# A change to a kernel

A Trainium2 kernel in raw Bass. Each change is traced through the code before it is run; then its result is given, and at the end why.

## The inputs

From the reference program:

~~~python
kernel_name = 'mk_perceiver_d2_seqx_r2_0c2e60'
~~~

The reference program's inputs, by name, type and shape:

~~~text
x: float32 [4, 128, 512]
ctx_1024: float32 [4, 2048, 512]
L0_xattn_Wq: float32 [512, 512]
L0_xattn_bq: float32 [512]
L0_xattn_Wk: float32 [512, 512]
L0_xattn_bk: float32 [512]
L0_xattn_Wv: float32 [512, 512]
L0_xattn_bv: float32 [512]
L0_xattn_Wo: float32 [512, 512]
L0_xattn_bo: float32 [512]
L0_attn_W_in: float32 [2320, 512]
L0_attn_conv_w: float32 [1280, 4]
L0_attn_conv_b: float32 [1280]
L0_attn_dt_bias: float32 [16]
L0_attn_A_log: float32 [16]
L0_attn_D_param: float32 [16]
L0_attn_norm_w: float32 [1024]
L0_attn_W_out: float32 [512, 1024]
L0_ffn_gate_w: float32 [8, 512]
L0_ffn_gate_b: float32 [8]
L0_ffn_expert_bias: float32 [8]
L0_ffn_w1: float32 [8, 512, 2048]
L0_ffn_b1: float32 [8, 2048]
L0_ffn_w2: float32 [8, 2048, 512]
L0_ffn_b2: float32 [8, 512]
L1_xattn_w_q: float32 [512, 512]
L1_xattn_b_q: float32 [512]
L1_xattn_w_kv: float32 [512, 1024]
L1_xattn_b_kv: float32 [1024]
L1_xattn_w_out: float32 [512, 512]
L1_xattn_b_out: float32 [512]
L1_attn_Wq: float32 [512, 512]
L1_attn_bq: float32 [512]
L1_attn_Wk: float32 [512, 512]
L1_attn_bk: float32 [512]
L1_attn_Wv: float32 [512, 512]
L1_attn_bv: float32 [512]
L1_attn_Wo: float32 [512, 512]
L1_attn_bo: float32 [512]
L1_ffn_gate_w: float32 [8, 512]
L1_ffn_w_gate: float32 [8, 256, 512]
L1_ffn_w_up: float32 [8, 256, 512]
L1_ffn_w_down: float32 [8, 512, 256]
~~~

## The kernel

This version passes the check below. Parts that the changes do not touch are left out, as marked.

~~~python
from contextlib import ExitStack
import math
import concourse.bass as bass
from concourse import mybir
F32 = mybir.dt.float32
ALU = mybir.AluOpType
ACT = mybir.ActivationFunctionType
AX = mybir.AxisListType
P = 128
B = 4
T = B * P
D = 512
KD = D // P
Z = 2048
ZB = 512
NZB = Z // ZB
ZC = Z // P
H = 16
DK = D // H
G = H // 4
# ... lines 21 to 27 left out
FQ = FF // 4
# ... lines 29 to 37 left out
for _name, _w in (("bq0", 4), ("bk0", 4), ("bq1", 4), ("bk1", 4), ("bv1x", 4), ("bq2", 4), ("bk2", 4),
# ... lines 39 to 72 left out
    def wait_read(self, eng, key):
        eng.wait_ge(self.read[self.reader[key]], self.count[key])
    def signal(self, key):
        return self.read[self.reader[key]]
def build(nc, a, out):
    ctx = ExitStack()
    with ctx:
        def sb(name, shape):
            return ctx.enter_context(nc.sbuf_tensor(name, shape, F32))
        def sem(name):
            return ctx.enter_context(nc.semaphore(name))
        F32R = mybir.dt.float32r
        def overlay(name, at, shape, dt=F32):
            size = 4 * math.prod(shape[1:])
            assert at + size <= OVERLAY, name
            return nc.alloc_sbuf_tensor_at(name, shape, dt, offset=overlay_at + at)
        X = sb("X", [P, B, D])
        xn = sb("xn", [P, B, D])
        cols = sb("cols", [P, NCOL])
        bv0 = sb("bv0", [P, D])
        heads_of = sb("heads_of", [P, 4])
        ident = sb("ident", [P, P])
        ramp8 = sb("ramp8", [P, E])
        stats = sb("stats", [P, B, 6])
        mv = sb("mv", [P, B, 2])
        small = sb("small", [P, 8, B])
        gat = sb("gat", [P, 6, B * E])
        topv = sb("topv", [P, 4, B])
        onehot = sb("onehot", [P, B, E])
        csum_blk = sb("csum_blk", [P, B * NZB, KD])
        csum = sb("csum", [P, KD, B])
        negmax = sb("negmax", [P, 2, 4])
        rsum = sb("rsum", [P, 2, 4, 2])
        osum = sb("osum", [P, 3, 4])
# ... lines 107 to 112 stand in the diff
        sb("fence", [P, (OVERLAY + 32) // 4])
# ... lines 114 to 121 stand in the diff
        wq0 = overlay("wq0", 124 * KB, [P, KD, D])
        probs = overlay("probs", 132 * KB, [P, Z])
        probsT = overlay("probsT", 140 * KB, [P, 4, 4, P])
        w_hi = overlay("w_hi", 148 * KB, [P, 2, KD, D], F32R)
        w_lo = overlay("w_lo", 164 * KB, [P, 2, KD, D], F32R)
        q_hi = overlay("q_hi", 180 * KB, [P, 4, P], F32R)
        q_lo = overlay("q_lo", 182 * KB, [P, 4, P], F32R)
        ARENA = 136 * 256
        arena = overlay("arena", 0, [P, ARENA])
        xnT = overlay("xnT", 136 * KB, [P, KD, T])
        rows = overlay("rows", 144 * KB, [P, NROW])
        dts = overlay("dts", 171 * KB, [P, 10, B * H])
        causal = overlay("causal", 174 * KB, [P, 4, P])
        upper = overlay("upper", 176 * KB, [P, P])
        later = overlay("later", 177 * KB, [P, P])
        count = overlay("count", 178 * KB, [P, P])
        ones = overlay("ones", 178 * KB + 512, [P, P])
        own = overlay("own", 179 * KB, [P, 8])
        route = overlay("route", 180 * KB, [P, 8, 2 * E])
        rank = overlay("rank", 181 * KB, [P, 2, B, E])
        slot = overlay("slot", 182 * KB, [P, B])
        expert = overlay("expert", 182 * KB + 64, [P, 4])
        expert_int = overlay("expert_int", 182 * KB + 96, [P, 4], mybir.dt.int32)
        def part(at, *shape, dt_p=P):
            n = math.prod(shape)
            assert at * 512 + n <= ARENA, (at, shape)
            v = arena[0:dt_p, at * 512:at * 512 + n]
# ... lines 149 to 171 left out
        w1q = [overlay(f"w1q{n}", 4 * n * (KD * FQ + 8), [P, KD * FQ + 4])[:] for n in range(NW)]
        w2q = [part(at, 4, D) for at in (27, 31, 56, 60)]
# ... lines 174 to 176 left out
        put = overlay("put", 40 * 2 * KB, [P, T], F32R)
        y_hi = overlay("y_hi", 41 * 2 * KB, [P, D], F32R)
        y_lo = overlay("y_lo", 46 * 2 * KB, [P, D], F32R)
# ... lines 180 to 183 left out
        wqA, wkA, wvA, woA, ctx_head = (part(at, KD, D) for at in (17, 21, 48, 52, 64))
# ... lines 185 to 194 left out
        wg = [part(at, KD, I1) for at in (17, 48)]
        wu = [part(at, KD, I1) for at in (19, 50)]
        wd = [part(at, IB, D) for at in (21, 52)]
        sgF = part(25, IB, P)
        huF = part(26, IB, P)
        ps = ctx.enter_context(nc.psum_tensor("ps", [P, 8, 512], F32))
        def col(name, i=0):
            return cols[:, COL[name][0] + i:COL[name][0] + i + 1]
# ... lines 203 to 209 left out
        dve_step = sem("dve_step")
        var_ready = [sem(f"var_ready{n}") for n in range(6)]
        rstd_guess = [sem(f"rstd_guess{n}") for n in range(6)]
        xn_ready = [sem(f"xn_ready{n}") for n in range(6)]
        s1 = [sem("s1_ready"), sem("s1_act"), sem("s1_dve")]
        s2 = [sem("s2_ready"), sem("s2_act"), sem("s2_dve")]
        s3 = [sem("s3_ready"), sem("s3_act"), sem("s3_dve")]
        ctx_loaded = [sem(f"ctx_loaded{j}") for j in range(NZB)]
        ctx_split = sem("ctx_split")
        ctx_summed = sem("ctx_summed")
        w_loaded = sem("w_loaded")
        w_split = sem("w_split")
        masks_made = sem("masks_made")
# ... lines 223 to 229 stand in the diff
        kv_hi = sem("kv_hi")
        kv_read = sem("kv_read")
        scores_ready = sem("scores_ready")
        max_part = sem("max_part")
        max_ready = sem("max_ready")
        probs_ready = sem("probs_ready")
        turned = sem("turned")
        probsT_read = {"act": sem("probsT_act"), "dve": sem("probsT_dve")}
        pv_done = sem("pv_done")
        norm_step = sem("norm_step")
        o_written = sem("o_written")
        wo0_loaded = sem("wo0_loaded")
        rows_loaded = sem("rows_loaded")
# ... lines 243 to 294 left out
        plan1 = turn_plan("n0") + [(("q0", m), "dve") for m in range(G)]
        tiles1 = Tiles(s1, plan1)
# ... lines 297 to 332 left out
        QSCALE = 1.0 / math.sqrt(DK)
# ... lines 334 to 337 left out
        PROLOGUE = NZB + ZC // 2
# ... lines 339 to 341 left out
        block = ctx.enter_context(nc.Block())
        @block.sync
        def _(sp):
            def wait_in_loop(semaphore, value):
                sp.wait_ge(semaphore, value)
                sp.sem_inc(sp_waited, 1)
            sp.dma_start(X[:], a["x"].rearrange("b p d -> p b d")).then_inc(x_loaded, 16)
            sp.dma_start(cols[:], a["cols"]).then_inc(consts_loaded, 16)
            sp.dma_start(bv0[:], a["bv0"]).then_inc(consts_loaded, 16)
            sp.dma_start(wq0[:], a["wq0"]).then_inc(w0_loaded, 16)
            sp.dma_start(w_raw[:], a["w_kv0"]).then_inc(w_loaded, 16)
            for j in range(NZB):
                sp.dma_start(ctx_raw[:, j], a["ctxT"][0, j]).then_inc(ctx_loaded[j], 16)
            with sp.Fori(0, B - 1) as b:
                for j in range(NZB):
                    wait_in_loop(kv_tile, b * 2 * H + (PROLOGUE + tiles_before(8 + j) + 1))
# ... lines 358 to 363 stand in the diff
            sp.wait_ge(o_written, B * G + 2)
            sp.dma_start(rows[:], a["rows"]).then_inc(rows_loaded, 16)
            def quarter_loads(e, q):
                sp.dma_start(w1q[q], a["w1"][bass.ds(e, 1), q].rearrange("o p f -> (o p) f"))\
                  .then_inc(w1_loaded[q], 16)
                sp.dma_start(w2q[q], a["w2"][bass.ds(e, 1), q].rearrange("o p k f -> (o p) k f"))\
                  .then_inc(w2_loaded[q], 16)
            sp.wait_ge(gated_ready, B)
            for q in range(4):
                quarter_loads(0, q)
            sp.wait_ge(tiles2.read["dve"], tiles2.count[("mo", B - 1)])
            sp.dma_start(b2, a["b2"]).then_inc(b2_loaded, 16)
            for dst, src in ((ctx_head, "ctx_head"), (wqA, "wqA"), (wkA, "wkA"), (wvA, "wvA"), (woA, "woA")):
                sp.dma_start(dst, a[src]).then_inc(wD_loaded, 16)
# ... lines 378 to 382 left out
            with sp.Fori(1, E) as t:
                tile_loads(t, t)
            sp.wait_ge(experts_known[0], 1)
            with sp.Fori(E, TILES) as t:
                tile_loads(t, sp.value_load(expert_int[0:1, bass.ds(t - E, 1)], min_val=0, max_val=E - 1))
            sp.wait_ge(h_written, 4 * TILES + 4)
            for dst, src in ((wqB, "wqB"), (wkB, "wkB"), (wvB, "wvB"), (woB, "woB")):
                sp.dma_start(dst, a[src]).then_inc(wE_loaded, 16)
            sp.wait_ge(tiles3.ready, tiles3.number[("o3", B - 1)] + 1)
            def small_loads(n, e):
                for dst, src in ((wg[n], "wg"), (wu[n], "wu"), (wd[n], "wd")):
                    sp.dma_start(dst, a[src][bass.ds(e, 1)].rearrange("o p k f -> (o p) k f"))\
                      .then_inc(wF_loaded[n], 16)
            with sp.Fori(0, E // 2) as i:
# ... lines 397 to 399 left out
            sp.wait_ge(experts_known[1], 1)
            for t in range(E, TILES):
                sp.wait_ge(down_done, t + 1)
                small_loads(t % 2, sp.value_load(expert_int[0:1, t - E:t - E + 1], min_val=0, max_val=E - 1))
            sp.wait_ge(y_added, 2 * B)
            sp.dma_start(out.rearrange("b p d -> p b d"), X[:]).then_inc(stored, 16)
            sp.wait_ge(stored, 16)
        @block.gpsimd
        def _(pool):
# ... lines 409 to 411 left out
                pool.affine_select(out=m, in_=m, compare_op=keep, fill=fill, base=0, pattern=pattern,
                                   channel_multiplier=channel).then_inc(made, 1)
            near_diagonal(ident[:], 0.0, ALU.not_equal, 1.0, [[-1, P]], 1, consts_made, 1)
            pool.iota(ramp8[:], [[-1, E]], base=E, channel_multiplier=0, allow_small_or_imprecise_dtypes=True)\
                .then_inc(consts_made, 1)
            pool.memset(heads_of[:], 0.0).then_inc(consts_made, 1)
            for r in range(4):
                pool.wait_ge(consts_made, 4 + r)
                pool.memset(heads_of[r * DK:(r + 1) * DK, r:r + 1], 1.0).then_inc(consts_made, 1)
            pool.wait_ge(consts_made, 8)
            def split_context(m, n):
                j, k = n // 2, slice(n % 2 * 2, n % 2 * 2 + 2)
                pool.wait_ge(ctx_hi_made, m + 1)
# ... lines 425 to 462 stand in the diff
            near_diagonal(causal[:], 0.0, ALU.is_gt, -MASK, [[0, 4], [-1, P]], 1, masks_made, 5)
            pool.memset(ones[:], 1.0).then_inc(masks_made, 1)
            pool.iota(count[:], [[1, P]], base=0, channel_multiplier=0, allow_small_or_imprecise_dtypes=True)\
                .then_inc(masks_made, 1)
            pool.iota(own[:], [[0, 8]], base=0, channel_multiplier=1, allow_small_or_imprecise_dtypes=True)\
                .then_inc(masks_made, 1)
            pool.wait_ge(tiles2.ready, tiles2.number[("o0", B - 1)] + 1)
            pool.memset(pre.rearrange("p m (b t) -> p m b t", b=B)[:, :, :, 0:TAPS - 1], 0.0)\
                .then_inc(pad_zero, 1)
            for st in ("3", "4"):
                tiles3.wait_read(pool, ("q" + st, G - 1))
                for n in range(4 * B):
                    b, r = n // 4, n % 4
                    if n >= 3:
                        tiles3.wait_ready(pool, ("s" + st, (n - 3) // 4, (n - 3) % 4))
                    pool.tensor_tensor(q_own[:, n % 3], qT[:, :, b * P:(b + 1) * P],
                                       heads_of[:, r:r + 1].unsqueeze(2).to_broadcast([P, G, P]), ALU.mult)\
                        .then_inc(q_own_ready, 1)
        @block.scalar
        def _(act):
# ... lines 483 to 489 left out
                step(act.activation(small[:, 1], small[:, 0], ACT.Ln))
                act.activation(small[:, 1], small[:, 1], ACT.Exp, scale=-0.5).then_inc(rstd_guess[n], 1)
            def turn_read(tiles, st, dst):
                for b in range(B):
                    turn_read_one(tiles, st, dst, b)
            def turn_read_one(tiles, st, dst, b):
                tiles.wait_ready(act, (st, "turn", b))
                act.activation(dst[:, :, b * P:(b + 1) * P],
                               ps[:, tiles.bank((st, "turn", b))].rearrange("p (k t) -> p k t", k=KD),
                               ACT.Copy).then_inc(tiles.read["act"], 1)
            rstd_start(0)
            act.wait_ge(w_loaded, 16)
            for n in range(2):
# ... lines 503 to 512 stand in the diff
                for c in range(2):
                    act.activation(probs[:, c * 1024:(c + 1) * 1024],
                                   ps[:, 2 * c:2 * c + 2].rearrange("p a z -> p (a z)"), ACT.Exp,
                                   bias=negmax[:, i % 2, 0:1], accum_out=rsum[:, (i // 4) % 2, i % 4, c:c + 1])\
                       .then_inc(probs_ready, 1)
            def probs_read(s, q):
                act.wait_ge(turned, 4 * s + (q + 1 + 4))
                act.activation(probsT[:, q], ps[:, 4].rearrange("p (c q) -> p c q", c=4), ACT.Copy)\
                   .then_inc(probsT_read["act"], 1)
            def context_rounded(batch, n):
                j, k = n // 2, slice(n % 2 * 2, n % 2 * 2 + 2)
                act.wait_ge(ctx_loaded[j], batch * 16 + 16)
                act.activation(ctx_hi[:, j, k], ctx_raw[:, j, k], ACT.Copy)\
                   .then_inc(ctx_hi_made, 1)
            def head(s, i, tile, b=None, before=True, scores=True, project=True, more_context=True):
# ... lines 528 to 534 stand in the diff
                    probs_read(s - 1, 2)
                if scores:
                    exps(s, i)
                if more_context and 9 <= i <= 12:
                    context_rounded(b + 1, 2 * (i - 9))
# ... lines 540 to 546 stand in the diff
                    head(b * H + i, i, b * 2 * H + (PROLOGUE + tiles_before(i)), b)
            for i in range(1, H + 1):
                head((B - 1) * H + i, i, (B - 1) * 2 * H + PROLOGUE + tiles_before(i), scores=i < H, project=i < H - G,
                     more_context=False)
            turn_read(tiles2, "a0", xnT)
            rstd_start(1)
            turn_read(tiles2, "n1", xnT)
            act.wait_ge(pad_zero, 1)
            preb = pre.rearrange("p m (b t) -> p m b t", b=B)
            def conv_sigmoid(m):
                act.wait_ge(conv_acc, m + 1)
                if m >= 4:
                    act.wait_ge(conv_ready, m - 3)
                act.activation(sig[:, m % 4], conv[:, m], ACT.Sigmoid).then_inc(conv_sig, 1)
            for m in range(CB):
                tiles2.wait_ready(act, ("xbc", m))
                act.activation(preb[:, m, :, TAPS - 1:], ps[:, tiles2.bank(("xbc", m))].rearrange("p (b t) -> p b t", b=B),
                               ACT.Copy).then_inc(tiles2.read["act"], 1)
# ... lines 565 to 580 left out
            for b in range(B):
                for f in range(2):
                    tiles2.wait_ready(act, ("xt", b, f))
                    act.activation(xtok[:, b, f * 512:(f + 1) * 512], ps[:, tiles2.bank(("xt", b, f))],
                                   ACT.Copy).then_inc(tiles2.read["act"], 1)
# ... lines 586 to 594 left out
            act.sem_inc(sq_ready, 1)
# ... lines 596 to 598 left out
            for b in range(B):
                for f in range(2):
                    tiles2.wait_ready(act, ("gturn", b, f))
                    act.activation(gT[:, 4 * f:4 * f + 4, b * P:(b + 1) * P],
                                   ps[:, tiles2.bank(("gturn", b, f))].rearrange("p (k t) -> p k t", k=4),
                                   ACT.Copy).then_inc(tiles2.read["act"], 1)
# ... lines 605 to 607 left out
            act.activation(onehotT, ps[0:E, tiles2.bank("oneT")], ACT.Copy).then_inc(tiles2.read["act"], 1)
            def tile_tokens(l, t):
                act.wait_ge(gathered[l], t + 1)
                act.activation(xg, ps[:, 3].rearrange("p (k s) -> p k s", k=KD), ACT.Copy).then_inc(xg_ready[l], 1)
            tile_tokens(0, 0)
            with act.Fori(0, TILES) as t:
                for q in range(4):
                    act.wait_ge(h_quarter, t * 4 + q + 1)
                    act.wait_ge(quarter_done, t * 4 + q + 3)
                    for m in range(4):
                        ins = act.activation(hT[q % 2][:, m], ps[:, q % 2, m * P:(m + 1) * P], ACT.Relu,
                                             bias=w1q[q][:, KD * FQ + m:KD * FQ + m + 1])
                    ins.then_inc(h_written, 1)
                tile_tokens(0, t + 1)
            def small_attention(st, norm, kbias, wait_w):
                rstd_start(norm)
                turn_read(tiles3, "n" + st, xnT)
                for m in range(G):
                    tiles3.wait_ready(act, ("k" + st, m))
                    act.activation(kT[:, m], ps[:, tiles3.bank(("k" + st, m))], ACT.Identity,
                                   bias=col(kbias, m)).then_inc(tiles3.read["act"], 1)
                if st == "3":
                    tiles3.wait_ready(act, "row0")
                    for m in range(G):
                        ins = act.activation(row0v[:, m], ps[:, tiles3.bank("row0"), m * B:(m + 1) * B],
                                             ACT.Identity, bias=col("bv1x", m), scale=1.0 / Z)
                    ins.then_inc(tiles3.read["act"], 1)
                base = 0 if st == "3" else B * G
                for scored, turned_, _ in attention_steps():
                    for b, r in scored:
# ... lines 638 to 643 left out
                        if st == "3":
                            if r == 0 and b >= 2:
                                tiles3.wait_read(act, ("pv3", b - 2, 0))
                            for g in range(G):
                                h = 4 * g + r
                                ins = act.activation(pr[:, n % 4, g * P:(g + 1) * P], sc[:, n % 4, g * P:(g + 1) * P],
                                                     ACT.Exp, bias=row_max[:, 1, n % 4, g:g + 1],
                                                     accum_out=sums[:, b % 2, 0, h:h + 1])
                            ins.then_inc(sm_exp, 1)
                        else:
                            bank = tiles3.bank(("s4", b, r))
                            for g in range(G):
                                ins = act.activation(pr[:, n % 4, g * P:(g + 1) * P], ps[:, bank, g * P:(g + 1) * P],
                                                     ACT.Exp, bias=row_max[:, 1, n % 4, g:g + 1])
                            ins.then_inc(tiles3.read["act"], 1)
                    for b, r in turned_:
# ... lines 660 to 662 left out
                        act.activation(prT[:, r], ps[:, tiles3.bank(("t" + st, b, r))], ACT.Copy)\
                           .then_inc(tiles3.read["act"], 1)
                for b in range(B):
                    turn_read_one(tiles3, "a" + st, xnT, b)
                    if st == "3":
                        tiles3.wait_read(act, ("a3", "turn", b))
                        act.activation(xnT[:, :, b * P:b * P + 1], row0v[:, :, b:b + 1], ACT.Copy)\
# ... lines 670 to 689 left out
        def _(dve):
# ... lines 691 to 703 left out
            def layernorm(n, with_stats=True):
# ... lines 705 to 714 left out
                for b in range(B):
                    dve.tensor_scalar(xn[:, b], X[:, b], mv[:, b, 0:1], small[:, 1, b:b + 1],
                                      ALU.subtract, ALU.mult).then_inc(xn_ready[n], 1)
            def add_output(tiles, st, bias=None):
                if bias is not None:
                    for b in range(B):
                        ins = dve.tensor_tensor(X[:, b], X[:, b], row(bias), ALU.add)
# ... lines 722 to 728 left out
                        dve.bn_stats(stats[:, b - 1], X[:, b - 1])
                tiles.wait_read(dve, (st, B - 1))
                step(dve.bn_stats(stats[:, B - 1], X[:, B - 1]))
            dve.wait_ge(consts_made, 8)
            dve.wait_ge(x_loaded, 16)
            layernorm(0)
            for n in range(2):
                dve.wait_ge(w_hi_made, n + 1)
                dve.tensor_tensor(w_lo[:, n], w_raw[:, n], w_hi[:, n].bitcast(F32), ALU.subtract).then_inc(w_split, 1)
            dve.wait_ge(consts_loaded, 32)
            for m in range(G):
                tiles1.wait_ready(dve, ("q0", m))
                dve.tensor_scalar(xn[:, :, m * P:(m + 1) * P],
# ... lines 742 to 752 stand in the diff
                                  bv0[:, pair * 2 * P:(pair + 1) * 2 * P].unsqueeze(1).to_broadcast([P, 2, 2 * P]),
                                  ALU.add).then_inc(kv_read, 1)
            def context_sum(batch, n):
                j, k = n // 2, slice(n % 2 * 2, n % 2 * 2 + 2)
                dve.wait_ge(ctx_loaded[j], batch * 16 + 16)
                dst = csum_blk[:, j, k] if isinstance(batch, int) else \
                    csum_blk[:, bass.ds(batch * NZB + j, 1), k].rearrange("p o k -> p (o k)")
                dve.tensor_reduce(dst, ctx_raw[:, j, k], AX.X, ALU.add).then_inc(ctx_summed, 1)
            def maxima(s, i):
                for c in range(2):
                    dve.wait_ge(scores_ready, 2 * s + c + 1)
                    ins = dve.tensor_reduce(negmax[:, i % 2, 1 + c:2 + c], ps[:, 2 * c:2 * c + 2], AX.XY, ALU.max)
                ins.then_inc(max_part, 1)
# ... lines 766 to 772 left out
            def group_output(n, g, batch):
                def own(ins, k):
                    ins.then_inc(norm_step, 1)
                    dve.wait_ge(norm_step, n * 3 + k)
                dve.wait_ge(pv_done, n * 4 + 4)
                own(dve.tensor_tensor(osum[:, 0], rsum[:, g % 2, :, 0], rsum[:, g % 2, :, 1], ALU.add), 1)
                own(dve.tensor_scalar(osum[:, 1], osum[:, 0], 1e-10, None, ALU.add), 2)
                own(dve.reciprocal(osum[:, 2], osum[:, 1]), 3)
                dst = xn[:, batch, g * P:(g + 1) * P] if isinstance(batch, int) else \
                    xn[:, bass.ds(batch, 1), g * P:(g + 1) * P].rearrange("p o t -> p (o t)")
                dve.tensor_tensor(dst.rearrange("p (h d) -> p h d", h=4),
                                  ps[:, 6, g % 2 * P:(g % 2 + 1) * P].rearrange("p (h d) -> p h d", h=4),
                                  osum[:, 2].unsqueeze(2).to_broadcast([P, 4, DK]), ALU.mult).then_inc(o_written, 1)
            def head(s, i, tile, b=None, before=True, scores=True, project=True, values=True, more_context=True):
                if scores:
                    maxima(s, i)
# ... lines 789 to 799 stand in the diff
                    for k, v in enumerate(value_tiles(i)[0]):
# ... lines 801 to 810 stand in the diff
            with dve.Fori(0, B - 1) as b:
                for i in range(1, H + 1):
                    head(b * H + i, i, b * 2 * H + (PROLOGUE + tiles_before(i)), b)
            for i in range(1, H + 1):
                head((B - 1) * H + i, i, (B - 1) * 2 * H + PROLOGUE + tiles_before(i), B - 1, scores=i < H,
                     project=i < H - G, values=i < 8, more_context=False)
            dve.wait_ge(rows_loaded, 16)
            dve.wait_ge(masks_made, 9)
            add_output(tiles2, "o0", "bo0")
            layernorm(1, with_stats=False)
            preb = pre.rearrange("p m (b t) -> p m b t", b=B)
            def silu(m):
                dve.wait_ge(conv_sig, m + 1)
                dve.tensor_tensor(conv[:, m], conv[:, m], sig[:, m % 4], ALU.mult).then_inc(conv_ready, 1)
            for m in range(CB):
                cm = conv[:, m].rearrange("p (b t) -> p b t", b=B)
                tiles2.wait_read(dve, ("xbc", m))
                step(dve.tensor_scalar(cm, preb[:, m, :, 0:P], col("conv_w", m * TAPS), col("conv_b", m),
                                       ALU.mult, ALU.add))
                for k in range(1, TAPS):
                    ins = dve.scalar_tensor_tensor(cm, preb[:, m, :, k:k + P], col("conv_w", m * TAPS + k), cm,
# ... lines 832 to 865 left out
            for b in range(B):
                tiles2.wait_read(dve, ("xt", b, 1))
                dve.tensor_tensor(dtx[:, b].rearrange("p (h d) -> p h d", h=H),
                                  xtok[:, b].rearrange("p (h d) -> p h d", h=H),
                                  dts[:, 8, b * H:(b + 1) * H].unsqueeze(2).to_broadcast([P, H, HD]),
# ... lines 871 to 878 left out
            def segments(n):
# ... lines 880 to 883 left out
                dve.tensor_tensor(seg[:, n % 4].rearrange("p (h j) -> p h j", h=4),
                                  later[:].unsqueeze(1).to_broadcast([P, 4, P]),
                                  dts[:, 9, o:o + 4].unsqueeze(2).to_broadcast([P, 4, P]),
                                  ALU.mult).then_inc(seg_ready, 1)
            def weights(n):
# ... lines 889 to 891 left out
                dve.tensor_tensor(d4, d4, GT[:, b].unsqueeze(1).to_broadcast([P, 4, P]), ALU.mult)\
# ... lines 893 to 895 left out
            for b in range(B):
# ... lines 897 to 900 left out
                for f in range(2):
                    o = slice(f * 512, (f + 1) * 512)
# ... lines 903 to 916 left out
            def gating(tiles, st, bias):
                for b in range(B):
                    tiles.wait_ready(dve, (st, b))
                    o = slice(b * E, (b + 1) * E)
                    src = ps[:, tiles.bank((st, b)), 0:E]
                    if bias:
# ... lines 923 to 927 left out
                if bias:
                    for b in range(B):
                        o = slice(b * E, (b + 1) * E)
# ... lines 931 to 935 left out
                step(dve.tensor_tensor(view(2), view(0), topv[:, 0].unsqueeze(2).to_broadcast([P, B, E]),
                                       ALU.is_equal))
                step(dve.tensor_tensor(view(3), view(2), ramp8[:].unsqueeze(1).to_broadcast([P, B, E]), ALU.mult))
                step(dve.tensor_reduce(topv[:, 2], view(3), AX.X, ALU.max))
                step(dve.tensor_tensor(view(1), view(3), topv[:, 2].unsqueeze(2).to_broadcast([P, B, E]),
                                       ALU.is_equal))
            gating(tiles2, "gate0", True)
            def route_tokens(tiles, l):
# ... lines 944 to 947 left out
                def by_batch(v):
                    return v.unsqueeze(1).to_broadcast([P, B, E])
# ... lines 950 to 956 left out
                for at, d in ((2, 1), (3, 2), (2, 4)):
                    step(dve.tensor_tensor(route[:, 5 - at, E:2 * E], route[:, at, E:2 * E],
                                           route[:, at, E - d:2 * E - d], ALU.add))
                upto = route[:, 3, E:2 * E]
                v = route[:, 5:5 + MORE, 0:E]
                step(dve.tensor_tensor(v, upto.unsqueeze(1).to_broadcast([P, MORE, E]),
                                       count[:, 0:MORE].unsqueeze(2).to_broadcast([P, MORE, E]), ALU.is_le))
# ... lines 964 to 966 left out
                step(dve.tensor_tensor(jump, upto, extra, ALU.subtract))
# ... lines 968 to 970 left out
                step(dve.tensor_tensor(rank[:, 0], rank[:, 0], by_batch(ramp8[:]), ALU.subtract))
# ... lines 972 to 977 left out
                dve.tensor_tensor(slot_diag, ident[:].unsqueeze(1).to_broadcast([P, B, P]),
                                  slot[:].unsqueeze(2).to_broadcast([P, B, P]), ALU.mult).then_inc(diag_ready[l], 1)
# ... lines 980 to 985 left out
            def put_tile(l):
                dve.tensor_scalar(put[:], slot_row, own[:, 0:1], None, ALU.is_equal).then_inc(put_ready[l], 1)
# ... lines 988 to 999 left out
            def tile_output(l, t):
# ... lines 1001 to 1003 left out
                dve.tensor_tensor(y_lo[:], ps[:, 2], y_hi[:].bitcast(F32), ALU.subtract).then_inc(y_written[l], 1)
                dve.wait_ge(combined[l], t + 2)
                dve.wait_ge(put_ready[l], t + 1)
                dve.tensor_scalar(own[:, 0:1], own[:, 0:1], float(P), None, ALU.add).then_inc(tile_step[l], 1)
# ... lines 1008 to 1017 left out
            def small_attention(st, norm, qbias, vbias, obias):
                layernorm(norm, with_stats=(st == "3"))
                for m in range(G):
                    tiles3.wait_ready(dve, ("q" + st, m))
                    dve.tensor_scalar(qT[:, m], ps[:, tiles3.bank(("q" + st, m))], col(qbias, m),
# ... lines 1023 to 1066 left out
                def outputs(b):
                    own_sums = sums[:, b % 2]
                    if st == "3":
# ... lines 1070 to 1072 left out
                        dve.tensor_tensor(heads(xn[:, b]), heads(ps[:, tiles3.bank(("pv3", b, 0))]),
                                          rinv[:, 2].unsqueeze(2).to_broadcast([P, H, DK]), ALU.mult)\
# ... lines 1075 to 1083 left out
                    for f in range(2):
                        hs, o = slice(8 * f, 8 * f + 8), slice(f * 256, (f + 1) * 256)
                        tiles3.wait_ready(dve, ("pv4", b, f))
                        src = ps[:, tiles3.bank(("pv4", b, f))].rearrange("p (h n d) -> p h n d", h=8, n=2)
                        for n, dst, factor in ((0, o1, 2), (1, xn, 3)):
                            ins = dve.tensor_tensor(dst[:, b, o].rearrange("p (h d) -> p h d", h=8), src[:, :, n],
                                                    rinv[:, factor, hs].unsqueeze(2).to_broadcast([P, 8, DK]), ALU.mult)
                        ins.then_inc(tiles3.read["dve"], 1)
                    tiles3.wait_read(dve, ("pv4", b, 1))
                    dve.tensor_tensor(xn[:, b], xn[:, b], o1[:, b], ALU.add).then_inc(attn_ready, 1)
# ... lines 1094 to 1104 left out
            dve.sem_inc(csum_ready, 1)
# ... lines 1106 to 1109 left out
            dve.sem_inc(choice_ready, 1)
            dve.wait_ge(choice_ready, 2)
            step(dve.tensor_scalar(own[:, 0:1], own[:, 0:1], -float(TILES * P), None, ALU.add))
# ... lines 1113 to 1133 left out
        def _(pe):
            def turn(tiles, st, src, wait):
                for b in range(B):
                    wait(b)
                    tiles.wait_free(pe, (st, "turn", b))
                    for k in range(KD):
                        ins = pe.transpose(ps[:, tiles.bank((st, "turn", b)), k * P:(k + 1) * P],
                                           src[:, b, k * P:(k + 1) * P], ident[:])
# ... lines 1142 to 1154 left out
            pe.sem_inc(kv_read, 1)
            pe.sem_inc(probs_ready, 2)
            pe.sem_inc(turned, 4)
            pe.sem_inc(probsT_read["act"], 1)
            pe.sem_inc(probsT_read["dve"], 1)
            pe.sem_inc(o_written, 2)
            pe.sem_inc(quarter_done, NW)
            pe.sem_inc(h_written, 4)
            for l in range(2):
                pe.sem_inc(y_written[l], 1)
                pe.sem_inc(combined[l], 1)
            pe.sem_inc(down_done, 2)
            pe.sem_inc(hu_ready, 1)
            pe.wait_ge(consts_made, 8)
            turn(tiles1, "n0", xn, lambda b: pe.wait_ge(xn_ready[0], b + 1))
            tiles1.wait_read(pe, ("n0", "turn", B - 1))
            pe.wait_ge(w0_loaded, 16)
            for m in range(G):
                by_channel(tiles1, ("q0", m), wq0, m, xnT0)
            tiles1.wait_read(pe, ("q0", G - 1))
            def three(out, a_hi, a_lo, b_hi, b_lo, first, last):
                pe.matmul(out, a_hi, b_hi, start=first, stop=False)
                pe.matmul(out, a_hi, b_lo, start=False, stop=False)
                return pe.matmul(out, a_lo, b_hi, start=False, stop=last)
            def project_k(tile, g, j):
                pe.wait_ge(kv_read, tile + 1)
                o = slice(g * P, (g + 1) * P)
                for k in range(KD):
                    ins = three(ps[:, 7], w_hi[:, 0, k, o], w_lo[:, 0, k, o], ctx_hi[:, j, k], ctx_lo[:, j, k],
                                k == 0, k == KD - 1)
                ins.then_inc(kv_tile, 1)
            def project_v(tile, v, pair):
                pe.wait_ge(kv_read, tile + 1)
                w = slice(pair * 2 * P, (pair + 1) * 2 * P)
                for c in range(2):
                    j, o = v // 2, slice((2 * (v % 2) + c) * P, (2 * (v % 2) + c + 1) * P)
                    for k in range(KD):
                        ins = three(ps[:, 7, c * 2 * P:(c + 1) * 2 * P], ctx_hi[:, j, k, o], ctx_lo[:, j, k, o],
                                    w_hi[:, 1, k, w], w_lo[:, 1, k, w], k == 0, k == KD - 1)
                ins.then_inc(kv_tile, 1)
            def scores_of(s, i, n, tile):
                g, r = (i // 4) % G, i % 4
# ... lines 1197 to 1207 stand in the diff
                pe.wait_ge(probs_ready, 2 * s + (q // 2 + 3))
                pe.wait_ge(probsT_read[READER[q % 2]], 2 * s + (q // 2 + 1))
                for c in range(4 * q, 4 * q + 4):
                    ins = pe.transpose(ps[:, 4 + q % 2, (c % 4) * P:(c % 4 + 1) * P],
                                       probs[:, c * P:(c + 1) * P], ident[:])
                ins.then_inc(turned, 1)
            def values(s, i, n, q):
                g, r = (i // 4) % G, i % 4
                pe.wait_ge(probsT_read[READER[q % 2]], 2 * s + (q // 2 + 2))
                if q == 0 and r == 0:
                    pe.wait_ge(o_written, n + 2)
                at, d = g % 2 * P + r * DK, g % 2 * P + r * DK
                for c in range(4 * q, 4 * q + 4):
                    ins = pe.matmul(ps[:, 6, at:at + DK], probsT[:, q, c % 4], V[g // 2][:, c, d:d + DK],
# ... lines 1222 to 1224 left out
            def head(s, i, n, tile, before=True, scores=True, project=True, more_values=True):
# ... lines 1226 to 1232 left out
                if project:
                    if i % H >= 12:
                        pe.wait_ge(ctx_split, n * 2 + (2 * NZB + 2 * (i % H - 12) + 2))
# ... lines 1236 to 1250 left out
            for j in range(NZB):
# ... lines 1252 to 1263 left out
            turn(tiles2, "a0", xn, lambda b: pe.wait_ge(o_written, B * G + 2))
# ... lines 1265 to 1268 left out
            turn(tiles2, "n1", xn, lambda b: pe.wait_ge(xn_ready[1], b + 1))
# ... lines 1270 to 1278 left out
            for b in range(B):
                for f in range(2):
# ... lines 1281 to 1283 left out
                    for c in range(4):
                        ins = pe.transpose(ps[:, tiles2.bank(key), c * P:(c + 1) * P],
                                           conv[:, 4 * f + c, b * P:(b + 1) * P], ident[:])
# ... lines 1287 to 1311 left out
            for b in range(B):
                pe.wait_ge(gated_ready, B + b + 1)
                for f in range(2):
                    key = ("gturn", b, f)
                    tiles2.wait_free(pe, key)
                    for c in range(4):
                        ins = pe.transpose(ps[:, tiles2.bank(key), c * P:(c + 1) * P],
                                           gated[:, b, (4 * f + c) * P:(4 * f + c + 1) * P], ident[:])
# ... lines 1320 to 1323 left out
            turn(tiles2, "n2", xn, lambda b: pe.wait_ge(xn_ready[2], b + 1))
# ... lines 1325 to 1339 left out
            for b in range(B):
                ins = pe.transpose(ps[0:E, tiles2.bank("oneT"), b * P:(b + 1) * P], onehot[:, b], ident[:])
# ... lines 1342 to 1348 left out
            def gather(l, t, chunks=range(KD)):
                pe.wait_ge(pick_ready[l], t + 1)
                for k in chunks:
                    for b in range(B):
                        ins = pe.matmul(ps[:, 3, k * P:(k + 1) * P], xn[:, b, k * P:(k + 1) * P], pick[:, b],
# ... lines 1354 to 1385 left out
            for b in range(B):
                pe.matmul(ps[:, 4 + b], ident[:], X[:, b], start=True, stop=False)
# ... lines 1388 to 1398 left out
            def small_attention(st, norm, wq, wk, wv, wo, kvT):
                turn(tiles3, "n" + st, xn, lambda b: pe.wait_ge(xn_ready[norm], b + 1))
# ... lines 1401 to 1418 left out
                for scored, turned_, valued in attention_steps():
# ... lines 1420 to 1428 left out
                    for b, r in turned_:
# ... lines 1430 to 1435 left out
                        for g in range(G):
                            ins = pe.transpose(ps[:, tiles3.bank(key), g * P:(g + 1) * P],
                                               pr[:, r, g * P:(g + 1) * P], ident[:])
                        ins.then_inc(tiles3.ready, 1)
                    for b in valued:
# ... lines 1441 to 1446 left out
                        w = parts * DK
# ... lines 1448 to 1455 left out
                if st == "3":
                    turn(tiles3, "a3", xn, lambda b: tiles3.wait_read(pe, ("pv3", b, 0)))
                else:
                    turn(tiles3, "a4", xn, lambda b: pe.wait_ge(attn_ready, b + 1))
# ... lines 1460 to 1466 left out
            turn(tiles3, "n5", xn, lambda b: pe.wait_ge(xn_ready[5], b + 1))
# ... lines 1468 to 1474 left out
            for b in range(B):
                pe.matmul(ps[:, 4 + b], ident[:], X[:, b], start=True, stop=True)
# ... lines 1477 to 1503 left out
def kernel(**inputs):
# ... lines 1505 to 1510 left out
    ctx = v["ctx_1024"]
    w_in = v["L0_attn_W_in"].T
    d_xbc, d_dt = DI, DI + CB * P
    arrays = {
        "x": v["x"],
        "ctxT": ctx.reshape(B, NZB, ZB, KD, P).transpose(0, 1, 4, 3, 2),
        "ctx_head": ctx[:, :P].reshape(B, P, KD, P).transpose(3, 2, 0, 1).reshape(P, KD, T),
# ... lines 1518 to 1555 left out
~~~

## The check

Each version is built for the chip and then run in the instruction-level simulator with its race detector on. The run must end, and the outputs must be finite and agree with the reference within bounds. A version can fail by a data race, a semaphore race, a deadlock, NaN or inf, wrong values, a read of memory that it has not written, or a refusal by the build. The simulator fills memory that was never written with NaN and refuses most reads of bytes that still belong to an earlier tile. The race detector takes semaphore waits and drains, with what follows from them, as order. Queue order serves between TensorE's matmuls and transposes, except in the row-tile case below; on another engine it does not order a compute instruction's write after an earlier compute instruction's read, whatever the distance. It also counts as data races, when nothing orders them, two engines on one PSUM bank and 32-partition quadrant, reads included; two matmuls from different row tiles of one tiling mode into one bank and quadrant; and two Pool instructions in which different Q7 cores both read or both write the same 16 partitions, the cores being counted from each operand's start partition. A wait on an engine's compute instruction covers its earlier compute instructions. Most reads of SBUF or PSUM bytes last written under another tensor's name are refused, padding included.

## Change 1, to the kernel above

~~~diff
--- before.py
+++ after.py
@@ -107,6 +107,7 @@
         rinv = sb("rinv", [P, 4, H])
         row_max = sb("row_max", [P, 2, 4, 4])
         sums = sb("sums", [P, 2, 2, H])
+        q_rounded = ctx.enter_context(nc.sbuf_tensor("q_rounded", [P, P], F32R))
         KB = 1024
         OVERLAY = 184 * KB
         overlay_at = -(-nc.sbuf_base // 32) * 32
@@ -114,8 +115,10 @@
         ctx_raw = overlay("ctx_raw", 36 * KB, [P, NZB, KD, ZB])
         ctx_hi = overlay("ctx_hi", 4 * KB, [P, NZB, KD, ZB], F32R)
         ctx_lo = overlay("ctx_lo", 36 * KB, [P, NZB, KD, ZB], F32R)
-        KT_hi = [overlay(f"KT_hi{n}", (68 + 16 * n) * KB, [P, Z], F32R) for n in range(2)]
-        KT_lo = [overlay(f"KT_lo{n}", (76 + 16 * n) * KB, [P, Z], F32R) for n in range(2)]
+        K_hi = overlay("K_hi", 0, [P, ZB], F32R)
+        K_lo = overlay("K_lo", 2 * KB, [P, ZB], F32R)
+        K_pair = [[overlay(f"K_pair{n}{m}", (68 + 16 * n + 8 * m) * KB, [P, Z], F32R) for m in range(2)]
+                  for n in range(2)]
         w_raw = overlay("w_raw", 84 * KB, [P, 2, KD, D])
         V = [overlay(f"V{n}", (100 + 16 * n) * KB, [P, ZC, 2 * P]) for n in range(2)]
         xnT0 = overlay("xnT0", 116 * KB, [P, KD, T])
@@ -223,7 +226,9 @@
         pool_step = sem("pool_step")
         q_ready = sem("q_ready")
         q_hi_made = sem("q_hi_made")
-        q_rest_made = sem("q_rest_made")
+        q_zeroed = sem("q_zeroed")
+        k_hi_paired = sem("k_hi_paired")
+        k_lo_paired = sem("k_lo_paired")
         w_hi_made = sem("w_hi_made")
         ctx_hi_made = sem("ctx_hi_made")
         kv_tile = sem("kv_tile")
@@ -358,6 +363,8 @@
                     sp.dma_start(ctx_raw[:, j], a["ctxT"][bass.ds(b + 1, 1), j].rearrange("o p k z -> (o p) k z"))\
                       .then_inc(ctx_loaded[j], 16)
             sp.wait_ge(kv_tile, PROLOGUE + 2 * H * B - 12)
+            sp.wait_ge(k_hi_paired, B * G * NZB)
+            sp.wait_ge(k_lo_paired, B * G * NZB)
             sp.dma_start(wo0, a["wo0"]).then_inc(wo0_loaded, 16)
             for dst, src in ((w_xbc, "w_xbc"), (w_zdt, "w_zdt"), (w_out, "w_out")):
                 sp.dma_start(dst, a[src]).then_inc(wB_loaded, 16)
@@ -425,38 +432,11 @@
                 pool.wait_ge(ctx_summed, m + 1)
                 pool.tensor_tensor(ctx_lo[:, j, k], ctx_raw[:, j, k], ctx_hi[:, j, k].bitcast(F32), ALU.subtract)\
                     .then_inc(ctx_split, 1)
-            def split_queries(n, q):
-                mask = heads_of[:].unsqueeze(2).to_broadcast([P, 4, P])
-                pool.sem_inc(pool_step, 1)
-                pool.tensor_tensor(q_hi[:], q, mask, ALU.mult).then_inc(q_hi_made, 1)
-                pool.wait_ge(q_hi_made, n + 1)
-                pool.sem_inc(pool_step, 1)
-                pool.tensor_tensor(q_lo[:], q, q_hi[:].bitcast(F32), ALU.subtract).then_inc(q_rest_made, 1)
-                pool.wait_ge(q_rest_made, n + 1)
-                pool.tensor_tensor(q_lo[:], q_lo[:].bitcast(F32), mask, ALU.mult).then_inc(q_ready, 1)
-            def queries(batch, g):
-                v = xn[:, batch, g * P:(g + 1) * P] if isinstance(batch, int) else \
-                    xn[:, bass.ds(batch, 1), g * P:(g + 1) * P].rearrange("p o t -> p (o t)")
-                return v.unsqueeze(1).to_broadcast([P, 4, P])
             for n in range(2 * NZB):
                 split_context(n, n)
-            tiles1.wait_read(pool, ("q0", G - 1))
-            split_queries(0, queries(0, 0))
-            def batch_splits(b, last):
-                for g in range(G):
-                    if g == 2 and not last:
-                        for n in range(2 * NZB):
-                            if n == 4:
-                                next_queries(b, g)
-                            split_context(b * 2 * NZB + (2 * NZB + n), n)
-                    elif not last or g < G - 1:
-                        next_queries(b, g)
-            def next_queries(b, g):
-                pool.wait_ge(scores_ready, b * 2 * H + (8 * g + 8))
-                split_queries(b * G + (g + 1), queries(b + 1 if g == G - 1 else b, (g + 1) % G))
             with pool.Fori(0, B - 1) as b:
-                batch_splits(b, False)
-            batch_splits(B - 1, True)
+                for n in range(2 * NZB):
+                    split_context(b * 2 * NZB + (2 * NZB + n), n)
             pool.wait_ge(o_written, B * G + 2)
             near_diagonal(upper[:], 1.0, ALU.is_ge, 0.0, [[1, P]], -1, masks_made, 1)
             near_diagonal(later[:], 1.0, ALU.is_gt, 0.0, [[-1, P]], 1, masks_made, 3)
@@ -503,10 +483,18 @@
                 act.activation(w_hi[:, n], w_raw[:, n], ACT.Copy).then_inc(w_hi_made, 1)
             turn_read(tiles1, "n0", xnT0)
             act.wait_ge(consts_loaded, 32)
-            def k_rounded(tile, g, j):
+            def k_rounded(k, tile, g, j):
                 act.wait_ge(kv_tile, tile + 1)
-                act.activation(KT_hi[g % 2][:, j * ZB:(j + 1) * ZB], ps[:, 7], ACT.Identity, bias=col("bk0", g))\
-                   .then_inc(kv_hi, 1)
+                if not (isinstance(k, int) and k == 0):
+                    act.wait_ge(k_hi_paired, k)
+                act.activation(K_hi[:], ps[:, 7], ACT.Identity, bias=col("bk0", g)).then_inc(kv_hi, 1)
+            def k_hi_pairs(k, g, j):
+                act.wait_ge(kv_hi, k + 1)
+                for r in range(4):
+                    at = r % 2 * 2 * DK
+                    ins = act.activation(K_pair[g % 2][r // 2][at:at + DK, j * ZB:(j + 1) * ZB],
+                                         K_hi[r * DK:(r + 1) * DK].bitcast(F32), ACT.Copy)
+                ins.then_inc(k_hi_paired, 1)
             def exps(s, i):
                 act.wait_ge(max_ready, s + 1)
                 act.wait_ge(turned, 4 * s + 4)
@@ -528,7 +516,8 @@
                 if before:
                     probs_read(s - 1, 0)
                 if project:
-                    k_rounded(tile, (i // 4 + 1) % G, i % 4)
+                    k_rounded(s + NZB, tile, (i // 4 + 1) % G, i % 4)
+                    k_hi_pairs(s + NZB, (i // 4 + 1) % G, i % 4)
                 if more_context and 10 <= i <= 13:
                     context_rounded(b + 1, 2 * (i - 10) + 1)
                 if before:
@@ -540,7 +529,8 @@
             for n in range(2 * NZB):
                 context_rounded(0, n)
             for j in range(NZB):
-                k_rounded(3 * j, 0, j)
+                k_rounded(j, 3 * j, 0, j)
+                k_hi_pairs(j, 0, j)
             head(0, 0, PROLOGUE, before=False, more_context=False)
             with act.Fori(0, B - 1) as b:
                 for i in range(1, H + 1):
@@ -742,11 +732,37 @@
                                   ps[:, tiles1.bank(("q0", m))].rearrange("p (b t) -> p b t", b=B), col("bq0", m), QSCALE,
                                   ALU.add, ALU.mult).then_inc(tiles1.read["dve"], 1)
             tiles1.wait_read(dve, ("q0", G - 1))
-            def k_rest(k, g, j):
+            for v in (q_hi, q_lo):
+                ins = dve.tensor_scalar(v[:], ident[:].unsqueeze(1).to_broadcast([P, 4, P]), 0.0, None, ALU.mult)
+            ins.then_inc(q_zeroed, 1)
+            dve.wait_ge(q_zeroed, 1)
+            def k_rest(k, tile, g, j):
                 dve.wait_ge(kv_hi, k + 1)
-                o = slice(j * ZB, (j + 1) * ZB)
-                dve.scalar_tensor_tensor(KT_lo[g % 2][:, o], ps[:, 7], col("bk0", g), KT_hi[g % 2][:, o].bitcast(F32),
+                if not (isinstance(k, int) and k == 0):
+                    dve.wait_ge(k_lo_paired, k)
+                dve.scalar_tensor_tensor(K_lo[:], ps[:, 7], col("bk0", g), K_hi[:].bitcast(F32),
                                          ALU.add, ALU.subtract).then_inc(kv_read, 1)
+                dve.wait_ge(kv_read, tile + 2)
+                for r in range(4):
+                    at = (r % 2 * 2 + 1) * DK
+                    ins = dve.tensor_copy(K_pair[g % 2][r // 2][at:at + DK, j * ZB:(j + 1) * ZB],
+                                          K_lo[r * DK:(r + 1) * DK].bitcast(F32))
+                ins.then_inc(k_lo_paired, 1)
+            def queries(n, batch, g):
+                def q(r0, r1):
+                    return xn[r0:r1, batch, g * P:(g + 1) * P] if isinstance(batch, int) else \
+                        xn[r0:r1, bass.ds(batch, 1), g * P:(g + 1) * P].rearrange("p o t -> p (o t)")
+                if not (isinstance(n, int) and n == 0):
+                    dve.wait_ge(q_ready, n)
+                dve.tensor_copy(q_rounded[:], q(0, P)).then_inc(q_hi_made, 1)
+                dve.wait_ge(q_hi_made, n + 1)
+                for r in range(4):
+                    own, rounded = q(r * DK, (r + 1) * DK), q_rounded[r * DK:(r + 1) * DK].bitcast(F32)
+                    for m in range(2):
+                        at = (r % 2 * 2 + m) * DK
+                        dve.tensor_copy(q_hi[at:at + DK, r], rounded)
+                        ins = dve.tensor_tensor(q_lo[at:at + DK, r], own, rounded, ALU.subtract)
+                ins.then_inc(q_ready, 1)
             def v_read(tile, v, pair):
                 dve.wait_ge(kv_tile, tile + 1)
                 dve.tensor_tensor(V[pair][:, 2 * v:2 * v + 2], ps[:, 7].rearrange("p (c d) -> p c d", c=2),
@@ -789,11 +805,14 @@
                 if before:
                     probs_read(s - 1, 1)
                 if project:
-                    k_rest(s + NZB, (i // 4 + 1) % G, i % 4)
+                    k_rest(s + NZB, tile, (i // 4 + 1) % G, i % 4)
                 if more_context and 10 <= i <= 13:
                     context_sum(b + 1, 2 * (i - 10) + 1)
                 if before:
                     probs_read(s - 1, 3)
+                if i % 4 == 3 and (i < H - 1 or more_context):
+                    g = (i + 1) // 4
+                    queries(b * G + g, b + g // G, g % G)
                 if more_context and 9 <= i <= 12:
                     context_sum(b + 1, 2 * (i - 9))
                 if values:
@@ -801,10 +820,11 @@
                         v_read(tile + (1 + k), v, value_tiles(i)[1])
                 if before and i % 4 == 0:
                     group_output(b * G + (i // 4 - 1), i // 4 - 1, b)
+            queries(0, 0, 0)
             for n in range(2 * NZB):
                 context_sum(0, n)
             for j in range(NZB):
-                k_rest(j, 0, j)
+                k_rest(j, 3 * j, 0, j)
                 v_read(3 * j + 1, 2 * j, 0)
                 v_read(3 * j + 2, 2 * j + 1, 0)
             head(0, 0, PROLOGUE, before=False, more_context=False)
@@ -1197,11 +1217,14 @@
                 if r == 0:
                     pe.wait_ge(q_ready, n + 1)
                     pe.wait_ge(kv_read, tile + 1)
+                    pe.wait_ge(k_hi_paired, n * NZB + NZB)
+                    pe.wait_ge(k_lo_paired, n * NZB + NZB)
                 for c in range(2):
                     pe.wait_ge(probs_ready, 2 * s + c + 1)
                     for z in range(2 * c, 2 * c + 2):
                         o = slice(z * ZB, (z + 1) * ZB)
-                        ins = three(ps[:, z], q_hi[:, r], q_lo[:, r], KT_hi[g % 2][:, o], KT_lo[g % 2][:, o], True, True)
+                        pe.matmul(ps[:, z], q_hi[:, r], K_pair[g % 2][r // 2][:, o], start=True, stop=False)
+                        ins = pe.matmul(ps[:, z], q_lo[:, r], K_pair[g % 2][r // 2][:, o], start=False, stop=True)
                     ins.then_inc(scores_ready, 1)
             READER = ("act", "dve")
             def turn_probs(s, q):
~~~

### Trace

1. Hunks in order.
- `q_rounded`: [P, P] F32R, 512 bytes per partition, placed before the overlay.
- `KT_hi`/`KT_lo` give way to `K_hi` (0–2 KB), `K_lo` (2–4 KB) and four `K_pair` tiles of 8 KB at 68, 76, 84 and 92 KB.
- Semaphores: `q_rest_made` goes; `q_zeroed`, `k_hi_paired`, `k_lo_paired` come.
- SP: two waits for `B * G * NZB` = 64 before the `wo0` load.
- Pool: query splitting goes; context splitting stays.
- ACT: `k_rounded` writes `K_hi`; `k_hi_pairs` copies 32-row blocks.
- DVE: zeroing of `q_hi`/`q_lo`, new `k_rest`, new `queries`, called in heads and once before the context sums.
- PE: two waits, and two matmuls in place of three.

2. Space. The visible small tensors add to 21312 bytes without `cols`, and 21824 with `q_rounded`. The overlay is 184 * 1024 = 188416, so 210240 in all. The Trainium skill's SBUF page leaves about 208 KiB, about 212,800 bytes. That leaves about 2,560 for the 32-byte fence slack, padding and `cols`, about 630 fp32 columns. `NCOL` is in lines left out, so the total cannot be closed exactly; growth is 512 bytes and nothing printed overflows.

3. Does the algebra hold? For head r, `K_pair[g % 2][r // 2]` has K_hi at row `r % 2 * 2 * DK` and K_lo at `(r % 2 * 2 + 1) * DK`. r=0: 0 and 32; r=1: 64 and 96; r=2 and r=3 repeat these in tile 1. `queries` puts the rounded q in both blocks of `q_hi[:, r]` (m=0,1) and the remainder in both of `q_lo[:, r]`. The other 64 rows are the zeros of `ident * 0`. The two matmuls give (q_hi + q_lo)·(K_hi + K_lo), which includes the product formerly dropped. Flags are start True then False on one bank. Values are right.

4. Are the operands legal? Copies move 32 rows between quadrant starts 0, 32, 64, 96. `dve.tensor_tensor(q_lo[...], own, rounded, ...)` reads both inputs from partition r*32, so the VectorE page's two-quadrant hazard does not arise. `scalar_tensor_tensor` has one PSUM input, and `K_hi` and `col` both start at 0. Matmul operands are all written as F32R tensors. Legal as printed.

5. `K_hi` on ACT. `k_rounded(k)` writes it and increments `kv_hi`; `k_hi_pairs` waits `kv_hi >= k + 1`, makes four copies, and increments `k_hi_paired`. The next write waits `k_hi_paired >= k`: k=1 needs 1, k=63 needs 63. Could DVE still be reading it? `kv_tile >= tile + 1` follows PE's `kv_read >= tile + 1`, met only after DVE's earlier `scalar_tensor_tensor`. Both reader engines are ordered.

6. `K_lo` on DVE. The write increments `kv_read`. PE's initial `sem_inc(kv_read, 1)` makes the count after K tile number tile equal to tile + 2. Prologue j=0: 2; j=3, tile 9: 11. The line `dve.wait_ge(kv_read, tile + 2)` matches exactly, and only this instruction can bring that value, since DVE makes the increments in order. The next overwrite waits `k_lo_paired >= k`. Closed.

7. Counts of pairs: prologue 4, `head(0, 0)` 1, loop 3*16 = 48, last batch i=1..11 gives 11; total 64, SP's constant. In head s, k = s + 4: s=0 gives 4, s=59 gives 63. PE at the first head of group n wants 4n+4. Group n's K tiles are 4n..4n+3, made in the heads of group n-1, so PE's demand refers to earlier heads. No cycle there.

8. Is `K_pair` overwritten while PE reads it? Head 4 writes `K_pair[0]` (group 2), last read by group 0's heads 0–3. ACT has passed `exps(3)`, which waits `max_ready >= 4`, which follows DVE's `maxima(3)` and `scores_ready >= 8`. DVE passed `maxima` itself. The same holds at head 16. `K_pair[1]` covers `w_raw`: first written at head 0. ACT's write follows `kv_tile`, and a projected tile needs `w_lo`; PE's wait on `w_split` is in lines left out. DVE's write follows the same `kv_tile` through ACT's `kv_hi`. All rows and columns of the tile are written before group 1 reads them, because both paired counts must be 8.

9. Does `queries` overwrite `q_hi` under PE? It is called when `i % 4 == 3`, after `maxima(s, i)` waited `scores_ready` for 2*s + 2. At i=3 that is 8, the last matmul of group 0. At i=15, 32. The last batch calls at 3, 7, 11 with n = 13, 14, 15, and skips 15. The loop gives n = 1..12, the early call n = 0: sixteen, no gap, so `q_ready` reaches n + 1 for each. `scores_of` receives n in lines left out; its use in `q_ready, n + 1` fits a running group number.

10. Inside `queries`: `q_rounded` is written after `q_ready >= n`, which covers the former readers; `q_hi_made >= n + 1` orders its readers. Zeroing is closed by `dve.wait_ge(q_zeroed, 1)`, and `ident` by the earlier `consts_made` 8. `xn` comes from `q0`, closed by `tiles1.wait_read(dve, ("q0", G - 1))`. Does `group_output` write `xn[b, g]` over an unfinished read? It waits `pv_done`, which follows that group's scores and hence `q_ready`, whose increment covers the earlier reads. Ordered.

11. Deadlock between DVE and PE? Before `queries` in head i, DVE waits on scores i, on transposes of s-1, on K tile i and, at i=11 in the loop, on `ctx_loaded[1]`. PE's next group waits `q_ready` at head i+1. PE's head body is left out, but ACT's order (`probs_read(s - 1, 0)`, K, then `exps`) shows these belong to head i. `queries` itself waits only on DVE's own increments. Nothing circular appears.

12. Pool. The remaining `split_context` waits on `ctx_hi_made` and `ctx_summed`, whose producers run n = 0..7 in order at i = 9..13. No wait on `pool_step` or `q_rest_made` is printed any more. Pool no longer stalls on `scores_ready`. The masks still follow `o_written`.

13. Bytes 0–4 KB. They lie in `arena`, which later stages use. SP's waits for both counts at 64 cover ACT's reads of `K_hi` and DVE's reads of `K_hi` and `K_lo` before the `wo0` load and those after it. What other engines write there comes after the attention's outputs in the printed code.

14. Weighing: no fault is found on any printed line. The riskiest access is the rewrite of `q_hi` and `q_lo` in `queries`, closed by the `scores_ready` wait in `maxima(s, i)`; next is the `K_hi` rewrite, closed by `kv_tile` with `k_hi_paired`. What remains is the hidden lines and a close space total. The forecast is a pass.

Verdict before the run: it passes the check (chance of passing: 82 in 100).

### Result

The version passed the check.

## Why change 1 passed

A near version failed with a data race:

~~~text
RaceCondition: Single-core race (core 0)
WRITE(K_hi_52) without proper synchronization with prior op READ(K_hi_52) which is Activation instruction #18, but this WRITE is only synchronized with Activation instructions through #17.
Prior Instruction I-636 : ACT Activation wait:S[kv_hi]>=1 out=[dt.float32r@K_pair00_54_set:[[2048, 32], [1, 512]]] in=[dt.float32@K_hi_52_set:[[512, 32], [1, 512]], 0, 1, 0] func=ActivationFunctionType.Copy 
[cut]
~~~

From that version to this one:

~~~diff
--- before.py
+++ after.py
@@ -364,4 +364,6 @@
                       .then_inc(ctx_loaded[j], 16)
             sp.wait_ge(kv_tile, PROLOGUE + 2 * H * B - 12)
+            sp.wait_ge(k_hi_paired, B * G * NZB)
+            sp.wait_ge(k_lo_paired, B * G * NZB)
             sp.dma_start(wo0, a["wo0"]).then_inc(wo0_loaded, 16)
             for dst, src in ((w_xbc, "w_xbc"), (w_zdt, "w_zdt"), (w_out, "w_out")):
@@ -482,6 +484,8 @@
             turn_read(tiles1, "n0", xnT0)
             act.wait_ge(consts_loaded, 32)
-            def k_rounded(tile, g, j):
+            def k_rounded(k, tile, g, j):
                 act.wait_ge(kv_tile, tile + 1)
+                if not (isinstance(k, int) and k == 0):
+                    act.wait_ge(k_hi_paired, k)
                 act.activation(K_hi[:], ps[:, 7], ACT.Identity, bias=col("bk0", g)).then_inc(kv_hi, 1)
             def k_hi_pairs(k, g, j):
@@ -513,5 +517,5 @@
                     probs_read(s - 1, 0)
                 if project:
-                    k_rounded(tile, (i // 4 + 1) % G, i % 4)
+                    k_rounded(s + NZB, tile, (i // 4 + 1) % G, i % 4)
                     k_hi_pairs(s + NZB, (i // 4 + 1) % G, i % 4)
                 if more_context and 10 <= i <= 13:
@@ -526,5 +530,5 @@
                 context_rounded(0, n)
             for j in range(NZB):
-                k_rounded(3 * j, 0, j)
+                k_rounded(j, 3 * j, 0, j)
                 k_hi_pairs(j, 0, j)
             head(0, 0, PROLOGUE, before=False, more_context=False)
@@ -735,4 +739,6 @@
             def k_rest(k, tile, g, j):
                 dve.wait_ge(kv_hi, k + 1)
+                if not (isinstance(k, int) and k == 0):
+                    dve.wait_ge(k_lo_paired, k)
                 dve.scalar_tensor_tensor(K_lo[:], ps[:, 7], col("bk0", g), K_hi[:].bitcast(F32),
                                          ALU.add, ALU.subtract).then_inc(kv_read, 1)
@@ -747,4 +753,6 @@
                     return xn[r0:r1, batch, g * P:(g + 1) * P] if isinstance(batch, int) else \
                         xn[r0:r1, bass.ds(batch, 1), g * P:(g + 1) * P].rearrange("p o t -> p (o t)")
+                if not (isinstance(n, int) and n == 0):
+                    dve.wait_ge(q_ready, n)
                 dve.tensor_copy(q_rounded[:], q(0, P)).then_inc(q_hi_made, 1)
                 dve.wait_ge(q_hi_made, n + 1)
~~~

`K_hi` is a single 2 KB buffer that ACT rewrites for each of the 64 K tiles. It is read by four ACT copies in `k_hi_pairs` and by DVE's `scalar_tensor_tensor`. The DVE read is ordered through `kv_read`, PE's `kv_read` wait and `kv_tile`. ACT's own copies are not on that path, so this is the likeliest place to break.

The line that holds it is `act.wait_ge(k_hi_paired, k)`. Trip k=1 needs 1, given by the last of the four copies for k=0, and a wait on a compute instruction covers the engine's earlier compute instructions. Trip 63 needs 63.

The near version lacks that wait. Its message names the prior read I-636, a 32-row Copy from `K_hi` into `K_pair00` waiting `kv_hi>=1`, hence k=0. The write knows Activation only through #17, and the read is #18. Likely #17 is the first `K_hi` write and the racing write is `k_rounded` at k=1; the cut message names neither.

The deciding rule is the check's: on an engine other than TensorE, queue order does not order a compute instruction's write after an earlier compute instruction's read. The message confirms it. The matching `k_lo_paired` wait orders the `K_lo` rewrite after DVE's own copies, but it looks redundant: DVE's later `v_read` or `probs_read` is covered through PE's waits, `kv_tile` and `kv_hi`. For `q_rounded` the `q_ready` wait looks redundant: `queries` follows the `scores_ready` wait in `maxima(s, i)`, and PE gives that count only after its own `q_ready` wait for the previous group, if the n of `scores_of` is the running group number. SP's two waits also differ between the versions; no version lacking only one of these waits is shown, and no run on a chip.

The trace in hindsight. The forecast was right. Step 5 decided it: it follows `K_hi` through `kv_tile` for DVE and separately through `k_hi_paired` for ACT's own copies, whose read is the one that raced in the near version. Steps 6 and 10 apply the same test to `K_lo` and `q_rounded`. The recount agrees: 4 + 1 + 48 + 11 = 64 paired tiles, 1 + 12 + 3 = 16 query calls, and 210240 bytes before `cols`. Steps 2, 8, 9 and 11 leaned on left-out lines: the width of `NCOL`, PE's wait on `w_split`, the n passed to `scores_of`, and PE's head order. The pass settles those doubts for the build and simulator only.

To carry over. When a change stages data in one buffer that an engine writes and then reads itself on every trip, check that the next trip's write is ordered after that engine's own last read, by a wait that covers it or an explicit drain. A path through the other reader does not cover it unless a wait on that path covers this read.
